# A change to a kernel

A Trainium2 kernel in raw Bass. Each change is traced through the code before it is run; then its result is given, and at the end why.

## The inputs

From the reference program:

~~~python
kernel_name = 'mk_vit_tower_d1_tok_img1024_r4_6f4315'
~~~

The reference program's inputs, by name, type and shape:

~~~text
x: float32 [64, 3, 96, 96]
L0_tok_W: float32 [256, 768]
L0_tok_b: float32 [256]
L0_tok_cls_token: float32 [1, 1, 256]
L0_tok_pos_embedding: float32 [1, 37, 256]
L0_attn_Wq: float32 [256, 256]
L0_attn_Wk: float32 [256, 256]
L0_attn_Wv: float32 [256, 256]
L0_attn_Wo: float32 [256, 256]
L0_attn_bo: float32 [256]
L0_ffn_router_w: float32 [64, 256]
L0_ffn_w_gate: float32 [64, 256, 192]
L0_ffn_w_up: float32 [64, 256, 192]
L0_ffn_w_down: float32 [64, 192, 256]
L0_ffn_ws_gate_up: float32 [256, 384]
L0_ffn_ws_down: float32 [192, 256]
~~~

## The kernel

This version passes the check below. Parts that the changes do not touch are left out, as marked.

~~~python
from contextlib import ExitStack
import concourse.bass as bass
from concourse import mybir
F32 = mybir.dt.float32
BF16 = mybir.dt.bfloat16
U32 = mybir.dt.uint32
I32 = mybir.dt.int32
ALU = mybir.AluOpType
ACT = mybir.ActivationFunctionType
AX = mybir.AxisListType.X
P = 128
BANK = 512
IMAGES, CH, SIDE, PATCH = 64, 3, 96, 16
PS = SIDE // PATCH
NP = PS * PS
S = NP + 1
D = 256
KD = D // P
H, HD = 16, 16
GI = 3
R = GI * S
# ... lines 22 to 27 stand in the diff
E, TOPK, F, CAP = 64, 8, 192, 128
FC, FP = 2, F // 2
SLOTS = E * CAP
ROW = D + E
NEG = -1e30
EPS = 1e-5
PAIR_ROWS = 2 * GI * CH * PS
PT_C = 2 * GI * S
HALF = 2
XCH = CH * HALF
RING = 20
EW = 2 * KD * F + FC * D
class Group:
    def __init__(self, b, c):
        self.q = 2 * b + c
        self.u = c % 2
        self.pair = b + c // 2
        last = isinstance(self.q, int) and self.q == GROUPS - 1
        self.images = IMAGES - GI * (GROUPS - 1) if last else GI
        self.rows = self.images * S
def vit_kernel(nc, x, W, b, cls, pos, Wq, Wk, Wv, Wo, bo, router_w, w_gate, w_up, w_down, ws_gate_up, ws_down, out):
    ctx = ExitStack()
    with ctx:
        def sb(name, shape, dt=F32):
            return ctx.enter_context(nc.sbuf_tensor(name, shape, dt))
        def sem(name):
            return ctx.enter_context(nc.semaphore(name))
# ... lines 55 to 58 left out
        before = sb("before", [P, R], BF16)
        ones = sb("ones", [P, R], BF16)
        headmask = sb("headmask", [P, HC])
        third = sb("third", [P, PC, PH])
        tri = sb("tri", [P, GI, S])
        causal = sb("causal", [P, S])
# ... lines 65 to 77 left out
        rT = sb("rT", [P, KD, E])
        wsgu = sb("wsgu", [P, KD, 2 * F])
        wsd = sb("wsd", [FP, FC, D])
        xraw = sb("xraw", [PAIR_ROWS, PATCH * SIDE])
        xw = sb("xw", [PAIR_ROWS, PS, PATCH * PATCH])
        pT = sb("pT", [P, XCH, PT_C])
        h = [sb(f"h{u}", [P, D]) for u in range(2)]
        hb = [sb(f"hb{u}", [P, D]) for u in range(2)]
        st1 = sb("st1", [P, 6])
        mv1 = sb("mv1", [P, 2])
        ve1 = sb("ve1", [P, 1])
        rs1 = sb("rs1", [P, 1])
        xn = sb("xn", [P, D])
        xnT = sb("xnT", [P, KD, GI, PH, S])
        qz = sb("qz", [P, KD, GI, R])
        kz = sb("kz", [P, KD, HC, R])
        vz = sb("vz", [R, GI, PC * PH, VW])
        sm = sb("sm", [P, H, S])
        mx = sb("mx", [P, H])
        sx = sb("sx", [P, H, S])
        prob = sb("prob", [P, H * S])
        probT = sb("probT", [P, PC, R])
        ctxsum = sb("ctxsum", [P, PC * PH, VW])
        rden = sb("rden", [P, H])
        cx = sb("cx", [P, H, HD])
        cxT = sb("cxT", [P, KD, R])
        h2 = [sb(f"h2{u}", [P, D]) for u in range(2)]
        st2 = sb("st2", [P, 6])
        mv2 = sb("mv2", [P, 2])
        ve2 = sb("ve2", [P, 1])
# ... lines 108 to 116 left out
        earlier = [sb(f"earlier{u}", [P, E], BF16) for u in range(2)]
# ... lines 118 to 133 left out
        xrow = [t.rearrange(dims)[:, c * ROW:(c + 1) * ROW] for t, dims in
                ((wT[:, :, :], "p a b -> p (a b)"), (kz[:, :, :, :], "p a b c -> p (a b c)")) for c in range(4)]
# ... lines 136 to 140 left out
        ps = ctx.enter_context(nc.psum_tensor("ps", [P, 8, BANK], F32))
# ... lines 142 to 159 left out
        wT_copied = sem("wT_copied")
        patches_turned = sem("patches_turned")
        patches_copied = sem("patches_copied")
        embedded = sem("embedded")
        h_ready = sem("h_ready")
        hb_ready = sem("hb_ready")
        ln1_stats = sem("ln1_stats")
        ln1_mean = sem("ln1_mean")
        ln1_var = sem("ln1_var")
        ln1_rstd = sem("ln1_rstd")
        xn_ready = sem("xn_ready")
        xn_turned = sem("xn_turned")
        xnT_ready = sem("xnT_ready")
# ... lines 173 to 185 stand in the diff
        sum_a = sem("sum_a")
        sum_b = sem("sum_b")
        sum_ready = sem("sum_ready")
        rden_ready = sem("rden_ready")
        cx_ready = sem("cx_ready")
        cx_turned = sem("cx_turned")
        cxT_ready = sem("cxT_ready")
        wo_done = sem("wo_done")
        h2_ready = sem("h2_ready")
        ln2_stats = sem("ln2_stats")
        ln2_mean = sem("ln2_mean")
        ln2_var = sem("ln2_var")
# ... lines 198 to 246 left out
        PAIRS = GROUPS // 2
        EPAIRS = E // 2
        def x_pair(pair, images):
            rows = images * CH * PS
# ... lines 251 to 266 left out
        def _(sp):
# ... lines 268 to 270 left out
            for i in range(GI):
                sp.dma_start(posb[S * i:S * i + S, :], pos[0, :, :]).then_inc(pos_landed, 16)
                sp.dma_start(posadd[S * i:S * i + 1, :], cls[0, :, :]).then_inc(pos_landed, 16)
                sp.dma_start(posadd[S * i + 1:S * i + S, :],
                             b.rearrange("(o d) -> o d", o=1).broadcast_to([NP, D])).then_inc(pos_landed, 16)
# ... lines 276 to 278 left out
            sp.dma_start(bo_sb[0:R, :], bo.rearrange("(o d) -> o d", o=1).broadcast_to([R, D])).then_inc(bo_landed, 16)
# ... lines 280 to 285 left out
            def load_x(pair, images=2 * GI):
                sp.wait_ge(x_sorted, pair)
                sp.dma_start(*x_pair(pair, images)).then_inc(x_landed, 16)
# ... lines 289 to 302 left out
            sp.dma_start(acc[1].rearrange("(a p) c -> p a c", p=FP),
                         zero[0:FP, 0:D].unsqueeze(1).broadcast_to([FP, (T + P) // FP, D])).then_inc(rows_cleared, 16)
# ... lines 305 to 319 left out
            for q in range(2 * PAIRS - 5, GROUPS):
# ... lines 321 to 342 left out
        def _(pool):
# ... lines 344 to 352 left out
            step(pool.memset(headmask[:, :], 1.0))
# ... lines 354 to 367 left out
            step(pool.affine_select(out=headmask[:, :], in_=headmask[:, :], compare_op=ALU.is_ge, fill=0.0, base=0,
                                    pattern=[[-HD, HC]], channel_multiplier=1))
            step(pool.affine_select(out=third[:, :, :], in_=third[:, :, :], compare_op=ALU.is_ge, fill=0.0, base=0,
                                    pattern=[[0, PC], [-S, PH]], channel_multiplier=1))
            step(pool.affine_select(out=tri[:, :, :], in_=tri[:, :, :], compare_op=ALU.is_ge, fill=NEG, base=0,
                                    pattern=[[-S, GI], [-1, S]], channel_multiplier=1))
            done()
            step(pool.affine_select(out=headmask[:, :], in_=headmask[:, :], compare_op=ALU.is_ge, fill=0.0,
                                    base=HD - 1, pattern=[[HD, HC]], channel_multiplier=-1))
            step(pool.affine_select(out=third[:, :, :], in_=third[:, :, :], compare_op=ALU.is_ge, fill=0.0,
                                    base=S - 1, pattern=[[0, PC], [S, PH]], channel_multiplier=-1))
# ... lines 379 to 382 left out
            def add_bo(g):
# ... lines 384 to 388 left out
                pool.tensor_tensor(hb[g.u][0:g.rows, :], h[g.u][0:g.rows, :], bo_sb[0:g.rows, :],
                                   ALU.add).then_inc(hb_ready, 1)
# ... lines 391 to 401 left out
            def turn(b, c):
                here = 2 * b + c
                known = isinstance(here, int)
                if not known or 0 <= here - 1 < GROUPS:
                    rstd(Group(b, c - 1), ve2, rs2, ln2_var, ln2_rstd)
                if not known or here + 1 < GROUPS:
# ... lines 408 to 410 left out
                if not known or 0 <= here - 2 < GROUPS:
                    if known and here == 2:
# ... lines 413 to 419 left out
            for i in range(GROUPS - 3, GROUPS + 2):
# ... lines 421 to 428 left out
            def add(c):
                pool.indirect_dma_start(
                    acc[c % 2], bass.IndirectOffsetOnAxis(ap=tok[c % 8][:, :].bitcast(U32), axis=0),
                    ysc[c % 4][:, :], None, compute_op=ALU.add,
                ).then_inc(added[c % 2], 16)
            def step_two(e, c):
                known = isinstance(e, int)
                u = (c - 1) % 2
                if not known or e >= 1:
                    pool.wait_ge(ysc_ready, e)
                if not known or e >= 3:
                    pool.wait_ge(added[u], 8 * (e - 1 - u))
                pool.wait_ge(tok_ready, e + 5 if not known else min(e + 5, E))
                if not known or e + 5 < E:
                    take_tok(e + 5, c + 5)
                if not known or e >= 1:
                    add(c - 1)
                if not known or e + 4 < E:
# ... lines 447 to 465 left out
        def _(act):
            def sort_x(pair, images):
                rows = images * CH * PS
# ... lines 469 to 471 left out
                nc.scalar.activation(xw[0:rows, :, :].rearrange("p w (i j) -> p w i j", i=PATCH),
                                     xraw[0:rows, :].rearrange("p (i w j) -> p w i j", i=PATCH, w=PS),
                                     ACT.Copy).then_inc(x_sorted, 1)
            sort_x(0, 2 * GI)
            for n in range(4):
                act.wait_ge(wT_turned, n + 1)
                if n < 3:
                    nc.scalar.activation(wT[:, 2 * n:2 * n + 2, :].rearrange("p a b -> p (a b)"),
                                         ps[:, n, 0:2 * D], ACT.Copy).then_inc(wT_copied, 1)
                else:
                    nc.scalar.activation(rT[:, :, :].rearrange("p a b -> p (a b)"), ps[:, n, 0:KD * E],
                                         ACT.Copy).then_inc(wT_copied, 1)
            def copy_patches(pair, n, images):
                half, w3 = n // 2, n % 2
                act.wait_ge(patches_turned, 4 * pair + n + 1)
                if not (isinstance(pair, int) and pair == 0):
                    act.wait_ge(embedded, 2 * pair)
                rows = images * CH * PS
                src = ps[:, 7, 0:3 * rows].rearrange("p (w b c r) -> p b c r w", w=3, b=images, c=CH)
                for c in range(CH):
                    dst = pT[:, c * HALF + half, :].rearrange("p (b s) -> p b s", s=S)[:, 0:images, 1:S].rearrange(
                        "p b (r w) -> p b r w", r=PS)
                    ins = nc.scalar.activation(dst[:, :, :, 3 * w3:3 * w3 + 3], src[:, :, c, :, :], ACT.Copy)
                ins.then_inc(patches_copied, 1)
            def copy_xnT(g):
                act.wait_ge(xn_turned, g.q + 1)
                if not (isinstance(g.q, int) and g.q == 0):
                    act.wait_ge(v_done, g.q)
                for k in range(KD):
                    src = ps[:, 1, k * R:k * R + g.rows].rearrange("p (i s) -> p i s", s=S)
                    ins = nc.scalar.activation(xnT[:, k, 0:g.images, :, :],
                                               src.unsqueeze(2).broadcast_to([P, g.images, PH, S]), ACT.Copy)
                ins.then_inc(xnT_ready, 1)
# ... lines 505 to 511 stand in the diff
                    dst = bass.AP(tensor=zero_diag.tensor, offset=zero_diag.offset,
# ... lines 513 to 519 stand in the diff
            def copy_cxT(g):
                act.wait_ge(cx_turned, g.q + 1)
                if not (isinstance(g.q, int) and g.q == 0):
                    act.wait_ge(wo_done, g.q)
                nc.scalar.activation(cxT[:, :, 0:g.rows], ps[:, 1, 0:KD * R].rearrange("p (k r) -> p k r", k=KD)[:, :, 0:g.rows],
                                     ACT.Copy).then_inc(cxT_ready, 1)
            def copy_xn2T(g):
                act.wait_ge(xn2_turned, g.q + 1)
                if not (isinstance(g.q, int) and g.q == 0):
# ... lines 529 to 540 stand in the diff
                    act.wait_ge(pv_done, g.q)
                a = ps[:, 2, 0:3 * R].rearrange("p (k r) -> p k r", k=3)
                z = ps[:, 3, 0:3 * R].rearrange("p (k r) -> p k r", k=3)
                nc.scalar.activation(probT[0:R, 0:3, 0:g.rows], a[0:R, :, 0:g.rows], ACT.Copy)
                nc.scalar.activation(probT[0:R, 3:5, 0:g.rows], z[0:R, 0:2, 0:g.rows], ACT.Copy)
                nc.scalar.activation(probT[0:S, 5, 0:g.rows], z[0:S, 2, 0:g.rows], ACT.Copy).then_inc(probT_ready, 1)
            def route_exp(g):
                act.wait_ge(shifted_ready, g.q + 1)
                if not (isinstance(g.q, int) and g.q == 0):
                    act.wait_ge(em_ready, g.q)
                nc.scalar.activation(ex[0:g.rows, :], shifted[0:g.rows, :], ACT.Exp).then_inc(ex_ready, 1)
            def shared_tanh(g):
# ... lines 553 to 555 left out
                nc.scalar.activation(th[:, :, 0:g.rows], ps[0:FP, 0, 0:2 * R].rearrange("p (k r) -> p k r", k=2)[:, :, 0:g.rows],
                                     ACT.Tanh, scale=0.5).then_inc(tanh_ready, 1)
            def turn(b, c):
                here = 2 * b + c
                known = isinstance(here, int)
                front = not known or here + 1 < GROUPS
                mid = not known or 0 <= here < GROUPS
                back = not known or 0 <= here - 1 < GROUPS
                pair = b + (c + 1) // 2
                images = 2 * GI
                if isinstance(pair, int):
                    images = min(images, IMAGES - 2 * GI * pair)
                turning = c % 2 == 1 and images > 0 and front
                if turning:
# ... lines 570 to 589 stand in the diff
                    sort_x(pair + 1, 2 * GI if not known else min(2 * GI, IMAGES - 2 * GI * (pair + 1)))
            act.wait_ge(consts_made, CONSTS)
            act.wait_ge(masks_made, 4)
            for i in range(-1, 3):
                turn(0, i)
            with act.Fori(1, PAIRS - 2) as b:
                turn(b, 1)
                turn(b, 2)
            for i in range(GROUPS - 3, GROUPS + 1):
                turn(0, i)
            def copy_xT(e, u):
                act.wait_ge(row_turned, e + 1)
                if not isinstance(e, int) or e >= 2:
                    act.wait_ge(e_gu_done, e - 1)
                nc.scalar.activation(xT[u][:, :, :].rearrange("p k r -> p (k r)"), ps[:, 2 + u, 0:KD * P],
                                     ACT.Copy).then_inc(xT_ready, 1)
# ... lines 606 to 610 left out
            def copy_hT(e, u):
# ... lines 612 to 614 left out
                nc.scalar.activation(hT[u][:, :, :].rearrange("p k r -> p (k r)"), ps[0:FP, 4 + u, 0:FC * P],
                                     ACT.Copy).then_inc(hT_ready, 1)
# ... lines 617 to 630 left out
        def _(pe):
# ... lines 632 to 644 left out
            def turn_patches(pair, n, images):
                half, w3 = n // 2, n % 2
                rows = images * CH * PS
                if n == 0:
                    pe.wait_ge(x_sorted, pair + 1)
                    if not (isinstance(pair, int) and pair < 1):
                        pe.wait_ge(res_ready, 2 * pair - 2)
                else:
                    pe.wait_ge(patches_copied, 4 * pair + n)
                for w in range(3):
                    ins = nc.tensor.transpose(ps[:, 7, w * rows:(w + 1) * rows],
                                              xw[0:rows, 3 * w3 + w, half * P:(half + 1) * P], ident[0:rows, 0:rows])
                ins.then_inc(patches_turned, 1)
# ... lines 658 to 675 left out
            def turn_xn(g):
                pe.wait_ge(xn_ready, g.q + 1)
                if not (isinstance(g.q, int) and g.q < 2):
                    pe.wait_ge(xn2T_ready, g.q - 1)
                elif g.q == 1:
                    pe.wait_ge(xnT_ready, 1)
                turn_two(g, xn, xn_turned)
            def project_qk(g):
                if isinstance(g.q, int) and g.q == 0:
                    pe.wait_ge(qk_landed, 32)
                pe.wait_ge(xnT_ready, g.q + 1)
                if not (isinstance(g.q, int) and g.q < 2):
# ... lines 688 to 693 stand in the diff
                                               xnT[:, k, 0:g.images, 0, :], start=(k == 0), stop=(k == KD - 1))
                ins.then_inc(qk_done, 1)
            def project_v(g):
                if isinstance(g.q, int) and g.q == 0:
                    pe.wait_ge(v_landed, 16)
                if not (isinstance(g.q, int) and g.q == 0):
                    pe.wait_ge(probT_ready, g.q)
                for i in range(g.images):
                    for k in range(KD):
                        ins = nc.tensor.matmul(ps[0:R, 2 + i // 2, (i % 2) * D:(i % 2 + 1) * D],
                                               xnT[:, k, i, :, :].rearrange("p a s -> p (a s)"), wv[:, k, :],
                                               start=(k == 0), stop=(k == KD - 1))
                ins.then_inc(v_done, 1)
            def scores(g, c):
# ... lines 708 to 722 stand in the diff
                    ins = nc.tensor.transpose(ps[0:cols, 2 + c // 3, (c % 3) * R:(c % 3) * R + g.rows],
                                              prob[0:g.rows, c * PH * S:c * PH * S + cols], ident[0:g.rows, 0:g.rows])
# ... lines 725 to 731 stand in the diff
                    ins = nc.tensor.matmul(
                        ps[0:g.rows, 5 + c // 3, 0:GI * 3 * wide].rearrange("p (i c w) -> p i c w", i=GI, c=3)[
                            :, 0:g.images, c % 3, :],
                        probT[0:rows, c, 0:g.rows],
                        vz[0:rows, 0:g.images, c * PH:(c + 1) * PH, :].rearrange("p i h d -> p i (h d)"),
                        start=True, stop=True)
                ins.then_inc(pv_done, 1)
            def turn_cx(g):
                pe.wait_ge(cx_ready, g.q + 1)
                if isinstance(g.q, int) and g.q == GROUPS - 1:
                    pe.wait_ge(xnT_ready, GROUPS)
                else:
# ... lines 744 to 754 left out
                ins.then_inc(wo_done, 1)
            def turn_xn2(g):
                pe.wait_ge(xn2_ready, g.q + 1)
                pe.wait_ge(cxT_ready, g.q + 1)
                turn_two(g, xs[g.u], xn2_turned)
            def route(g):
                pe.wait_ge(xn2T_ready, g.q + 1)
                pe.wait_ge(h2_ready, g.q + 1)
                for k in range(KD):
                    ins = nc.tensor.matmul(ps[0:g.rows, 4, 0:E], xn2T[:, k, 0:g.rows], rT[:, k, :],
                                           start=(k == 0), stop=(k == KD - 1))
                ins.then_inc(router_done, 1)
# ... lines 767 to 777 stand in the diff
                                               xn2T[:, k, 0:g.rows], start=(k == 0), stop=(k == KD - 1))
                ins.then_inc(gu_done, 1)
            def shared_down(g):
                pe.wait_ge(hs_ready, g.q + 1)
                pe.wait_ge(h_ready, min(g.q + 3, GROUPS) if isinstance(g.q, int) else g.q + 3)
                for j in range(FC):
                    ins = nc.tensor.matmul(ps[0:g.rows, 7, 0:D], hs[:, j, 0:g.rows], wsd[:, j, :],
                                           start=(j == 0), stop=(j == FC - 1))
                ins.then_inc(down_done, 1)
            def places(g):
                pe.wait_ge(chosen_ready, g.q + 1)
                pe.wait_ge(earlier_ready, g.q + 1)
# ... lines 790 to 794 left out
            def turn(b, c):
                here = 2 * b + c
                known = isinstance(here, int)
                front = not known or here + 1 < GROUPS
                mid = not known or 0 <= here < GROUPS
                back = not known or 0 <= here - 1 < GROUPS
                pair = b + (c + 1) // 2
                images = 2 * GI
                if isinstance(pair, int):
                    images = min(images, IMAGES - 2 * GI * pair)
                turning = c % 2 == 1 and images > 0 and front
                if turning:
# ... lines 807 to 844 stand in the diff
                turn(b, 1)
                turn(b, 2)
            for i in range(GROUPS - 3, GROUPS + 1):
                turn(0, i)
            pe.wait_ge(res_ready, GROUPS)
            pe.wait_ge(room_ready, GROUPS)
            def turn_rows(e, c, lap):
                pe.wait_ge(row_landed[c], 16 * (lap + 1))
                if not isinstance(e, int) or e >= 2:
                    pe.wait_ge(xT_ready, e - 1)
                for k in range(KD):
                    ins = nc.tensor.transpose(ps[:, 2 + c % 2, k * P:(k + 1) * P], xrow[c][:, k:D:KD], ident[:, :])
# ... lines 857 to 900 left out
        def _(dve):
# ... lines 902 to 908 left out
            for i in range(GI):
                V.tensor_copy(vz[:, i, :, HD], third[0:R, :, :].rearrange("p c r -> p (c r)")).then_inc(masks_made, 1)
            V.tensor_scalar(causal[:, :], tri[:, 0, :], third[:, 0, 0:1], None, ALU.mult).then_inc(dve_const, 1)
            for i in range(1, GI):
                dve.wait_ge(dve_const, i)
                V.scalar_tensor_tensor(out=causal[:, :], in0=tri[:, i, :], scalar=third[:, 0, i:i + 1],
                                       in1=causal[:, :], op0=ALU.mult, op1=ALU.add).then_inc(dve_const, 1)
            dve.wait_ge(pos_landed, 16 * 3 * GI)
            V.tensor_tensor(posb[0:R, :], posb[0:R, :], posadd[0:R, :], ALU.add).then_inc(masks_made, 1)
# ... lines 918 to 923 left out
            def norm(g, src, st, mv, ve, stats, mean, var):
# ... lines 925 to 929 left out
                V.tensor_scalar(ve[0:g.rows, :], mv[0:g.rows, 1:2], EPS, None, ALU.add).then_inc(var, 1)
            def tokens(g):
# ... lines 932 to 935 left out
                V.tensor_tensor(h[g.u][0:r, :], ps[0:r, 7, 0:D], posb[0:r, :], ALU.add).then_inc(h_ready, 1)
                dve.wait_ge(h_ready, g.q + 1)
                norm(g, h[g.u][0:r, :], st1, mv1, ve1, ln1_stats, ln1_mean, ln1_var)
            def normed(g):
# ... lines 940 to 942 left out
                    dve.wait_ge(xn_turned, g.q)
                V.tensor_scalar(xn[0:r, :], h[g.u][0:r, :], mv1[0:r, 0:1], rs1[0:r, 0:1], ALU.subtract,
                                ALU.mult).then_inc(xn_ready, 1)
            def copy_v(g):
                n = g.images
                dve.wait_ge(v_done, g.q + 1)
                if not (isinstance(g.q, int) and g.q == 0):
                    dve.wait_ge(pv_done, g.q)
                src = ps[0:R, 2:4, :].rearrange("p a b -> p (a b)")[:, 0:n * D].rearrange("p (i h d) -> p i h d", i=n, h=H)
                for i in range(n):
                    ins = V.tensor_tensor(vz[:, i, 0:H, 0:HD], src[:, i],
# ... lines 954 to 974 stand in the diff
                wide = PH * VW
                o = ps[0:r, 5:7, 0:3 * GI * wide].rearrange("p a (i w) -> p a i w", i=GI)
                s4 = ctxsum[0:r, :, :].rearrange("p (a w) d -> p a (w d)", a=2)
                V.tensor_scalar(s4, o[:, :, 0, :], third[0:r, 0, 0:1], None, ALU.mult).then_inc(sum_a, 1)
                for i in range(1, g.images):
                    dve.wait_ge((sum_a, sum_b)[i - 1], g.q + 1)
                    V.scalar_tensor_tensor(out=s4, in0=o[:, :, i, :], scalar=third[0:r, 0, i:i + 1], in1=s4,
                                           op0=ALU.mult, op1=ALU.add).then_inc((sum_b, sum_ready)[i - 1], 1)
                if g.images == 1:
                    dve.wait_ge(sum_a, g.q + 1)
                    V.tensor_copy(rden[0:r, 0:1], ctxsum[0:r, 0:1, 0]).then_inc(sum_ready, 1)
                dve.wait_ge(sum_ready, g.q + 1)
                V.reciprocal(rden[0:r, :], ctxsum[0:r, 0:H, HD]).then_inc(rden_ready, 1)
                dve.wait_ge(rden_ready, g.q + 1)
                if not (isinstance(g.q, int) and g.q == 0):
                    dve.wait_ge(cx_turned, g.q)
                V.tensor_tensor(cx[0:r, :, :], ctxsum[0:r, 0:H, 0:HD], rden[0:r, :].unsqueeze(2).broadcast_to([r, H, HD]),
                                ALU.mult).then_inc(cx_ready, 1)
            def residual(g):
                r = g.rows
                dve.wait_ge(wo_done, g.q + 1)
                dve.wait_ge(hb_ready, g.q + 1)
# ... lines 997 to 1002 stand in the diff
                if not (isinstance(g.q, int) and g.q < 2):
                    dve.wait_ge(row_stored[g.u], 16 * g.pair)
                dve.wait_ge(ln2_rstd, g.q + 1)
                V.tensor_scalar(xs[g.u][0:r, 0:D], h2[g.u][0:r, :], mv2[0:r, 0:1], rs2[0:r, 0:1], ALU.subtract,
                                ALU.mult).then_inc(xn2_ready, 1)
            def choose(g):
                r = g.rows
                dve.wait_ge(router_done, g.q + 1)
                V.tensor_copy(lg[0:r, :], ps[0:r, 4, 0:E]).then_inc(logits_ready, 1)
                constant_wait()
                dve.wait_ge(logits_ready, g.q + 1)
# ... lines 1014 to 1019 left out
                V.tensor_scalar(shifted[0:r, :], lg[0:r, :], top[0:r, 0:1], None, ALU.subtract).then_inc(shifted_ready, 1)
# ... lines 1021 to 1023 left out
                if not (isinstance(g.q, int) and g.q == GROUPS - 1):
                    if not (isinstance(g.q, int) and g.q == 0):
                        dve.wait_ge(places_done, g.q)
                    V.tensor_tensor(earlier[1 - g.u][0:R, :], earlier[g.u][0:R, :], chosen[g.u][0:R, :],
                                    ALU.add).then_inc(earlier_ready, 1)
            def weigh(g):
                r = g.rows
                dve.wait_ge(ex_ready, g.q + 1)
                V.tensor_tensor_reduce(em[0:r, :], ex[0:r, :], chosen[g.u][0:r, :], 1.0, 0.0, ALU.mult, ALU.add,
# ... lines 1033 to 1036 left out
                V.tensor_scalar(xs[g.u][0:r, D:D + E], em[0:r, :], wrec[0:r, 0:1], None, ALU.mult).then_inc(row_ready, 1)
            def place(g):
                r = g.rows
                dve.wait_ge(places_done, g.q + 1)
                V.scalar_tensor_tensor(out=room[0:r, :], in0=ps[0:r, 4, 0:E], scalar=float(-E), in1=base[0:r, :],
                                       op0=ALU.mult, op1=ALU.add)
                V.scalar_tensor_tensor(out=fits[0:r, :], in0=ps[0:r, 4, 0:E], scalar=float(CAP),
                                       in1=chosen[g.u][0:r, :], op0=ALU.is_lt, op1=ALU.mult).then_inc(room_ready, 1)
                dve.wait_ge(room_ready, g.q + 1)
                V.tensor_tensor(code[0:r, :], room[0:r, :], fits[0:r, :], ALU.mult).then_inc(code_ready, 1)
                constant_wait()
                dve.wait_ge(code_ready, g.q + 1)
                V.max(top2[0:r, :], code[0:r, :]).then_inc(top2_ready, 1)
                dve.wait_ge(top2_ready, g.q + 1)
                V.tensor_scalar(idx[g.u][0:r, :], top2[0:r, :], -1.0, float(SLOTS), ALU.mult, ALU.add).then_inc(idx_ready, 1)
            def shared_gate(g):
# ... lines 1053 to 1055 left out
                V.scalar_tensor_tensor(out=g1[:, :, 0:r], in0=th[:, :, 0:r], scalar=1.0, in1=gu[:, 0:2, 0:r],
                                       op0=ALU.add, op1=ALU.mult).then_inc(g1_ready, 1)
# ... lines 1058 to 1060 left out
                V.scalar_tensor_tensor(out=hs[:, :, 0:r], in0=g1[:, :, 0:r], scalar=0.5, in1=gu[:, 2:4, 0:r],
                                       op0=ALU.mult, op1=ALU.mult).then_inc(hs_ready, 1)
            def shared_add(g):
                r = g.rows
                dve.wait_ge(down_done, g.q + 1)
                if not (isinstance(g.q, int) and g.q < 2):
                    dve.wait_ge(res_stored[g.u], 16 * g.pair)
                V.tensor_tensor(res[g.u][0:r, :], ps[0:r, 7, 0:D], h2[g.u][0:r, :], ALU.add).then_inc(res_ready, 1)
            def turn(b, c):
                here = 2 * b + c
                known = isinstance(here, int)
                front = not known or here + 1 < GROUPS
# ... lines 1073 to 1083 stand in the diff
                    choose(Group(b, c - 1))
                if front:
                    normed(Group(b, c + 1))
# ... lines 1087 to 1102 stand in the diff
                if not isinstance(e, int) or e >= 2:
                    dve.wait_ge(hh_turned, e - 1)
                V.tensor_tensor(hh[u][:, :], sg[u][:, :], ps[:, u, F:2 * F], ALU.mult).then_inc(hh_ready, 1)
            def weighed(e, u, c):
                dve.wait_ge(e_down_done, e + 1)
                if not isinstance(e, int) or e >= 4:
                    dve.wait_ge(added[u], 8 * (e - u) - 16)
                V.tensor_scalar(ysc[c % 4][:, :], ps[:, 6 + u, 0:D], xrow[c][:, bass.ds(D + e, 1)], None,
                                ALU.mult).then_inc(ysc_ready, 1)
            def experts(m, first=False):
                for c in range(8):
                    e = 8 * m + c
# ... lines 1115 to 1121 left out
            for n in range(len(OUT_PARTS)):
                dve.wait_ge(sums_landed[n], 32)
                V.tensor_tensor(out_tile(0, n), out_tile(0, n), out_tile(1, n), ALU.add).then_inc(out_ready, 1)
# ... lines 1125 to 1127 left out
_OUTS = [((IMAGES, S, D), 'float32')]
# ... lines 1129 to 1146 left out
~~~

## The check

Each version is built for the chip and then run in the instruction-level simulator with its race detector on. The run must end, and the outputs must be finite and agree with the reference within bounds. A version can fail by a data race, a semaphore race, a deadlock, NaN or inf, wrong values, a read of memory that it has not written, or a refusal by the build. The simulator fills memory that was never written with NaN and refuses most reads of bytes that still belong to an earlier tile.

## Change 1, to the kernel above

~~~diff
--- before.py
+++ after.py
@@ -22,6 +22,7 @@
 GROUPS = -(-IMAGES // GI)
 T = IMAGES * S
 HC = H // KD
+HA = 5
 PH = 3
 PC = -(-H // PH)
 VW = HD + 1
@@ -173,13 +174,14 @@
         qk_done = sem("qk_done")
         q_ready = sem("q_ready")
         k_ready = sem("k_ready")
+        k_more_ready = sem("k_more_ready")
         v_done = sem("v_done")
         v_ready = sem("v_ready")
-        scores_done = sem("scores_done")
-        masked = sem("masked")
-        max_ready = sem("max_ready")
-        lowered = sem("lowered")
-        prob_ready = sem("prob_ready")
+        scores_done = [sem(f"scores_done{c}") for c in range(KD)]
+        masked = [sem(f"masked{c}") for c in range(KD)]
+        max_ready = [sem(f"max_ready{c}") for c in range(KD)]
+        lowered = [sem(f"lowered{c}") for c in range(KD)]
+        prob_ready = [sem(f"prob_ready{c}") for c in range(KD)]
         prob_turned = sem("prob_turned")
         probT_ready = sem("probT_ready")
         pv_done = sem("pv_done")
@@ -505,7 +507,7 @@
             def copy_q(g):
                 act.wait_ge(qk_done, g.q + 1)
                 if not (isinstance(g.q, int) and g.q == 0):
-                    act.wait_ge(scores_done, g.q)
+                    act.wait_ge(scores_done[1], g.q)
                 qk = ps[:, 0, 0:4 * R].rearrange("p (k r) -> p k r", k=4)
                 for c in range(KD):
                     zero_diag = qz[:, c, :, :].rearrange("p i r -> p (i r)")
@@ -513,7 +515,7 @@
                                   ap=[zero_diag.ap[0], [R + S, g.images], [1, S]])
                     ins = nc.scalar.activation(dst, qk[:, c, 0:g.rows].rearrange("p (i s) -> p i s", i=g.images), ACT.Copy)
                 ins.then_inc(q_ready, 1)
-                for hd in range(HC):
+                for hd in range(HA):
                     ins = nc.scalar.activation(kz[:, :, hd, 0:g.rows], qk[:, KD:2 * KD, 0:g.rows], ACT.Copy,
                                                scale=headmask[:, hd:hd + 1])
                 ins.then_inc(k_ready, 1)
@@ -529,12 +531,13 @@
                     act.wait_ge(gu_done, g.q)
                 nc.scalar.activation(xn2T[:, :, 0:g.rows], ps[:, 1, 0:KD * R].rearrange("p (k r) -> p k r", k=KD)[:, :, 0:g.rows],
                                      ACT.Copy).then_inc(xn2T_ready, 1)
-            def exp_probs(g):
-                act.wait_ge(lowered, g.q + 1)
+            def exp_probs(g, c):
+                act.wait_ge(lowered[c], g.q + 1)
                 if not (isinstance(g.q, int) and g.q == 0):
                     act.wait_ge(prob_turned, g.q)
-                nc.scalar.activation(prob[0:g.rows, :], sx[0:g.rows, :, :].rearrange("p h s -> p (h s)"), ACT.Exp,
-                                     scale=float(HD) ** -0.5).then_inc(prob_ready, 1)
+                nc.scalar.activation(prob[0:g.rows, c * HC * S:(c + 1) * HC * S],
+                                     sx[0:g.rows, c * HC:(c + 1) * HC, :].rearrange("p h s -> p (h s)"), ACT.Exp,
+                                     scale=float(HD) ** -0.5).then_inc(prob_ready[c], 1)
             def copy_probT(g):
                 act.wait_ge(prob_turned, g.q + 1)
                 if not (isinstance(g.q, int) and g.q == 0):
@@ -570,20 +573,25 @@
                     copy_patches(pair, 0, images)
                 if mid:
                     copy_q(Group(b, c))
+                if turning:
+                    copy_patches(pair, 1, images)
                 if back:
                     copy_cxT(Group(b, c - 1))
                 if turning:
-                    for n in range(1, 4):
-                        copy_patches(pair, n, images)
+                    copy_patches(pair, 2, images)
+                if mid:
+                    exp_probs(Group(b, c), 0)
+                if turning:
+                    copy_patches(pair, 3, images)
+                if mid:
+                    exp_probs(Group(b, c), 1)
                 if back:
                     copy_xn2T(Group(b, c - 1))
                 if mid:
-                    exp_probs(Group(b, c))
+                    copy_probT(Group(b, c))
                 if back:
                     shared_tanh(Group(b, c - 1))
                     route_exp(Group(b, c - 1))
-                if mid:
-                    copy_probT(Group(b, c))
                 if front:
                     copy_xnT(Group(b, c + 1))
                 if c % 2 == 0 and (not known or 2 * pair + 2 < GROUPS):
@@ -688,6 +696,7 @@
                     pe.wait_ge(hs_ready, g.q - 1)
                 elif g.q == 1:
                     pe.wait_ge(k_ready, 1)
+                    pe.wait_ge(k_more_ready, 1)
                 for c in range(2 * KD):
                     for k in range(KD):
                         ins = nc.tensor.matmul(ps[:, 0, c * R:c * R + g.rows], wqk[:, k, c * P:(c + 1) * P],
@@ -708,15 +717,16 @@
                 if c == 0:
                     pe.wait_ge(q_ready, g.q + 1)
                     pe.wait_ge(k_ready, g.q + 1)
+                    pe.wait_ge(k_more_ready, g.q + 1)
                     if not (isinstance(g.q, int) and g.q == 0):
                         pe.wait_ge(sum_ready, g.q)
                 for i in range(g.images):
                     ins = nc.tensor.matmul(ps[0:g.rows, 5 + c, 0:HC * S], qz[:, c, i, 0:g.rows],
                                            kz[:, c, :, S * i:S * i + S], start=(i == 0), stop=(i == g.images - 1))
-                if c == 1:
-                    ins.then_inc(scores_done, 1)
+                ins.then_inc(scores_done[c], 1)
             def turn_probs(g):
-                pe.wait_ge(prob_ready, g.q + 1)
+                for c in range(KD):
+                    pe.wait_ge(prob_ready[c], g.q + 1)
                 pe.wait_ge(v_ready, g.q + 1)
                 for c in range(PC):
                     cols = min(PH * S, H * S - c * PH * S)
@@ -725,7 +735,8 @@
                 ins.then_inc(prob_turned, 1)
             def context(g):
                 pe.wait_ge(probT_ready, g.q + 1)
-                pe.wait_ge(masked, g.q + 1)
+                for c in range(KD):
+                    pe.wait_ge(masked[c], g.q + 1)
                 for c in range(PC):
                     rows = min(PH * S, H * S - c * PH * S)
                     wide = PH * VW
@@ -767,11 +778,9 @@
             def shared_up(g):
                 if isinstance(g.q, int) and g.q == 0:
                     pe.wait_ge(shared_landed, 32)
-                if isinstance(g.q, int) and g.q == GROUPS - 1:
-                    pe.wait_ge(k_ready, GROUPS)
-                else:
-                    pe.wait_ge(k_ready, g.q + 2)
-                    pe.wait_ge(q_ready, g.q + 2)
+                behind = GROUPS if isinstance(g.q, int) and g.q == GROUPS - 1 else g.q + 2
+                pe.wait_ge(k_ready, behind)
+                pe.wait_ge(k_more_ready, behind)
                 for j in range(2 * FC):
                     for k in range(KD):
                         ins = nc.tensor.matmul(ps[0:FP, 0, j * R:j * R + g.rows], wsgu[:, k, j * FP:(j + 1) * FP],
@@ -807,38 +816,38 @@
                     turn_patches(pair, 0, images)
                 if mid:
                     project_qk(Group(b, c))
+                if turning:
+                    turn_patches(pair, 1, images)
+                if mid:
+                    project_v(Group(b, c))
                 if back:
                     turn_cx(Group(b, c - 1))
                 if turning:
-                    turn_patches(pair, 1, images)
-                if mid:
-                    project_v(Group(b, c))
-                if turning:
                     turn_patches(pair, 2, images)
+                if mid:
+                    scores(Group(b, c), 0)
                 if back:
                     project_o(Group(b, c - 1))
-                if mid:
-                    scores(Group(b, c), 0)
                 if turning:
                     turn_patches(pair, 3, images)
                 if mid:
                     scores(Group(b, c), 1)
-                if back:
-                    turn_xn2(Group(b, c - 1))
                 if front:
                     embed(Group(b, c + 1))
                 if back:
+                    turn_xn2(Group(b, c - 1))
+                if mid:
+                    turn_probs(Group(b, c))
+                if back:
                     route(Group(b, c - 1))
                     shared_up(Group(b, c - 1))
                 if mid:
-                    turn_probs(Group(b, c))
+                    context(Group(b, c))
                 if front:
                     turn_xn(Group(b, c + 1))
                 if back:
                     shared_down(Group(b, c - 1))
                     places(Group(b, c - 1))
-                if mid:
-                    context(Group(b, c))
             for i in range(-1, 3):
                 turn(0, i)
             with pe.Fori(1, PAIRS - 2) as b:
@@ -954,21 +963,27 @@
                                           third[0:R, :, :].rearrange("p c r -> p (c r)")[:, 0:H].unsqueeze(2).broadcast_to([R, H, HD]),
                                           ALU.mult)
                 ins.then_inc(v_ready, 1)
-            def softmax(g):
+            def more_keys(g):
+                dve.wait_ge(qk_done, g.q + 1)
+                if not (isinstance(g.q, int) and g.q == 0):
+                    dve.wait_ge(scores_done[1], g.q)
+                k = ps[:, 0, KD * R:2 * KD * R].rearrange("p (k r) -> p k r", k=KD)
+                for hd in range(HA, HC):
+                    ins = V.tensor_scalar(kz[:, :, hd, 0:g.rows], k[:, :, 0:g.rows], headmask[:, hd:hd + 1], None, ALU.mult)
+                ins.then_inc(k_more_ready, 1)
+            def softmax(g, c):
                 r = g.rows
-                dve.wait_ge(scores_done, g.q + 1)
-                for c in range(KD):
-                    ins = V.tensor_tensor(sm[0:r, c * HC:(c + 1) * HC, :],
-                                          ps[0:r, 5 + c, 0:HC * S].rearrange("p (h s) -> p h s", h=HC),
-                                          causal[0:r, :].unsqueeze(1).broadcast_to([r, HC, S]), ALU.add)
-                ins.then_inc(masked, 1)
-                dve.wait_ge(masked, g.q + 1)
-                V.tensor_reduce(mx[0:r, :], sm[0:r, :, :], AX, ALU.max).then_inc(max_ready, 1)
-                dve.wait_ge(max_ready, g.q + 1)
-                if not (isinstance(g.q, int) and g.q == 0):
-                    dve.wait_ge(prob_ready, g.q)
-                V.tensor_tensor(sx[0:r, :, :], sm[0:r, :, :], mx[0:r, :].unsqueeze(2).broadcast_to([r, H, S]),
-                                ALU.subtract).then_inc(lowered, 1)
+                hs_c = slice(c * HC, (c + 1) * HC)
+                dve.wait_ge(scores_done[c], g.q + 1)
+                V.tensor_tensor(sm[0:r, hs_c, :], ps[0:r, 5 + c, 0:HC * S].rearrange("p (h s) -> p h s", h=HC),
+                                causal[0:r, :].unsqueeze(1).broadcast_to([r, HC, S]), ALU.add).then_inc(masked[c], 1)
+                dve.wait_ge(masked[c], g.q + 1)
+                V.tensor_reduce(mx[0:r, hs_c], sm[0:r, hs_c, :], AX, ALU.max).then_inc(max_ready[c], 1)
+                dve.wait_ge(max_ready[c], g.q + 1)
+                if not (isinstance(g.q, int) and g.q == 0):
+                    dve.wait_ge(prob_ready[c], g.q)
+                V.tensor_tensor(sx[0:r, hs_c, :], sm[0:r, hs_c, :], mx[0:r, hs_c].unsqueeze(2).broadcast_to([r, HC, S]),
+                                ALU.subtract).then_inc(lowered[c], 1)
             def gather_context(g):
                 r = g.rows
                 dve.wait_ge(pv_done, g.q + 1)
@@ -997,6 +1012,8 @@
                 V.tensor_tensor(h2[g.u][0:r, :], ps[0:r, 4, 0:D], hb[g.u][0:r, :], ALU.add).then_inc(h2_ready, 1)
                 dve.wait_ge(h2_ready, g.q + 1)
                 norm(g, h2[g.u][0:r, :], st2, mv2, ve2, ln2_stats, ln2_mean, ln2_var)
+            def normed_two(g):
+                r = g.rows
                 if not (isinstance(g.q, int) and g.q < 2):
                     dve.wait_ge(scattered[g.u], 16 * TOPK * g.pair)
                 V.tensor_scalar(number[g.u][:, :], number[g.u][:, :], 2.0 * R, None, ALU.add).then_inc(number_ready, 1)
@@ -1073,11 +1090,18 @@
                 mid = not known or 0 <= here < GROUPS
                 back = not known or 0 <= here - 1 < GROUPS
                 if mid:
+                    more_keys(Group(b, c))
+                if not known or 0 <= here - 2 < GROUPS:
+                    place(Group(b, c - 2))
+                if mid:
                     copy_v(Group(b, c))
+                    softmax(Group(b, c), 0)
                 if back:
                     residual(Group(b, c - 1))
                 if mid:
-                    softmax(Group(b, c))
+                    softmax(Group(b, c), 1)
+                if back:
+                    normed_two(Group(b, c - 1))
                 if front:
                     tokens(Group(b, c + 1))
                 if back:
@@ -1087,16 +1111,16 @@
                 if back:
                     shared_gate(Group(b, c - 1))
                     weigh(Group(b, c - 1))
+                if mid:
+                    gather_context(Group(b, c))
+                if back:
                     shared_add(Group(b, c - 1))
-                    place(Group(b, c - 1))
-                if mid:
-                    gather_context(Group(b, c))
             for i in range(-1, 3):
                 turn(0, i)
             with dve.Fori(1, PAIRS - 2) as b:
                 turn(b, 1)
                 turn(b, 2)
-            for i in range(GROUPS - 3, GROUPS + 1):
+            for i in range(GROUPS - 3, GROUPS + 2):
                 turn(0, i)
             def hidden(e, u):
                 dve.wait_ge(silu_ready, e + 1)
~~~

### Trace

1. Hunks in order.
- `HA = 5`, with `HC = 8`, `KD = 2`, `R = 111`.
- New `k_more_ready`; `scores_done`, `masked`, `max_ready`, `lowered`, `prob_ready` become pairs indexed by c.
- `copy_q` waits on `scores_done[1]`; ScalarE writes `kz` heads 0..4 only, reading bank 0.
- `exp_probs(g, c)`: half of `sx` into half of `prob`.
- ACT `turn` reordered; `copy_probT` moves before `shared_tanh`.
- `project_qk`, q = 1: adds `k_more_ready >= 1`.
- `scores`: adds `k_more_ready`; one increment per c (banks 5, 6).
- `turn_probs`, `context`: wait on both halves.
- `shared_up`: waits on `k_ready`, `k_more_ready`; drops `q_ready`.
- PE `turn` reordered: `embed`, `turn_probs`, `context` earlier.
- New `more_keys` on VectorE: reads bank 0, writes `kz` heads 5..7; `softmax(g, c)`.
- `residual` split, with `normed_two`.
- DVE `turn`: `place` one turn later (bank 4), `gather_context` before `shared_add`; tail loop to `GROUPS + 2`.

2. Bank 0 after `project_qk`. The matmuls write `ps[:, 0, c * R:c * R + g.rows]` for c = 0..3, columns 0..443, then `qk_done` rises. ACT: `act.wait_ge(qk_done, g.q + 1)`, then reads `qk[:, c, 0:g.rows]` (columns 0..221) twice and `qk[:, KD:2 * KD, 0:g.rows]` (columns 222..443) five times. DVE: `dve.wait_ge(qk_done, g.q + 1)`, then reads `k = ps[:, 0, KD * R:2 * KD * R]` (columns 222..443) three times. Both use all 128 partitions, so all four quadrants of bank 0.

Does anything order the two readers? For q = 0: ACT's turn -1 holds `copy_patches(0, 0..3)` and `copy_xnT(0)`; turn 0 opens with `copy_q(0)`, whose only wait is `qk_done >= 1`. DVE's turn -1 holds `tokens(0)` and `normed(0)`; turn 0 opens with `more_keys(0)`, whose only wait is also `qk_done >= 1`. `more_keys` has no wait on `q_ready` or `k_ready`, and `copy_q` has none on `k_more_ready`. Both engines are idle on the same increment and start together.

For q = 5 and q = 21 the waits are `qk_done >= q + 1` and `scores_done[1] >= q` on both sides, again identical and both raised by TensorE. The Trainium skill, "PSUM — Partial Sum Buffer", states that two different engines on one bank and quadrant at the same time raise the collision error, a ScalarE read with a VectorE read included, whatever the columns, and that colliding readers mostly get wrong data. This pair is an unordered PSUM bank conflict in every group, first in group 0.

3. `kz` contents. ACT writes heads 0..4, DVE heads 5..7, disjoint bytes; `scores` at c = 0 awaits both `k_ready` and `k_more_ready` at q + 1. Overwrite is held by `scores_done[1] >= q`; the Trainium skill, "TensorE: Matmul & The Clock Gate", states that matmuls complete in program order, so this covers c = 0. The operands of `more_keys` are one PSUM tensor and one fp32 SBUF pointer scalar: legal. `headmask` is made by Pool; DVE's wait for it lies in lines 902 to 908, left out.

4. Reuse of bank 0 by TensorE. `shared_up(q)` awaits both key semaphores at q + 2 (22 for q = 21). `q_ready` is dropped, but the q copies precede the k copies on ScalarE, whose queue the PSUM page gives as strict FIFO; that orders issue, and whether `k_ready` alone marks the q reads complete, the Trainium skill does not say. A second path exists: `scores(q+1, 0)` awaits `q_ready >= q + 2` and stands before `shared_up(q)` in the PE turn. For q = 21, `scores(21, 0)` awaited `q_ready >= 22` a turn earlier. Closed. `project_qk(q)` awaits `hs_ready >= q - 1`, after `shared_up(q-2)`, which awaited both key semaphores at q.

5. Banks 5 and 6. `softmax(g, 0)` reads bank 5 while `scores(g, 1)` writes bank 6: different banks. `context` awaits both `masked`. `scores(q, 0)` awaits `sum_ready >= q`, and `scores(q, 1)` follows it. `gather_context(q)` follows `softmax(q, 1)` on the same engine. No conflict here.

6. `sx` and `prob`. `lowered[c]` gates the exp, `prob_ready[c] >= q` gates the next write of that half of `sx`, `prob_turned >= q` gates the overwrite of `prob`. Columns 0..295 and 296..591 cover `H * S = 592`. Each semaphore has one increment per group, so every count is unambiguous.

7. Bank 4 with the late `place`. PE turn t: `project_o(t-1)`, `route(t-1)`, `places(t-1)`. `place(t-1)` now reads bank 4 in DVE turn t + 1, and `project_o(t)` writes it in PE turn t + 1. Is the write held? Before `project_o(t)` come `scores(t+1, 0)` with `k_more_ready >= t + 2`, but `more_keys(t+1)` precedes `place(t-1)` on DVE, so that does not cover it. The waits of `project_o` are in lines 744 to 754, left out; the point stays open. A wait there on `room_ready` would not cycle, since `place(t-1)` itself awaits from PE only `places(t-1)` of turn t, and `more_keys(t+1)` before it needs `project_qk(t+1)`, which precedes `project_o(t)` on PE.

8. Banks 2 and 3. `project_v(q)` awaits `probT_ready >= q`; `turn_probs` awaits `v_ready`; `copy_v` awaits `pv_done >= q`. Unchanged and sufficient. Bank 1: `turn_xn(t+1)` awaits `xn2T_ready >= t`, raised by `copy_xn2T(t-1)` in the same turn; `turn_xn2` awaits `cxT_ready`.

9. Cycles, odd turn t. ACT `copy_patches 1`, `copy_cxT(t-1)`, `copy_patches 2`, exp 0, `copy_patches 3` match PE `turn_patches 1`, `turn_cx`, `turn_patches 2`, `scores 0`, `turn_patches 3`. `residual(t-1)` needs `project_o(t-1)`, which precedes `scores(t, 1)`. `turn_xn2(t-1)` needs `normed_two(t-1)`, after `softmax(t, 1)`, whose scores are issued earlier. `shared_down(t-1)` needs `h_ready >= t + 2` from `tokens(t+1)`, after `embed(t+1)`. `gather_context(t)` needs `context(t)`, which needs `copy_probT(t)`, placed after `copy_xn2T(t-1)`; all precede. `turn_patches(pair, 0)` at t = 2·pair − 1 needs `res_ready >= 2·pair − 2`, from `shared_add(t-2)` in turn t − 1. The waits of `embed` and Pool's turn are left out. The printed waits form no cycle.

10. Tail. DVE's static turns -1..2, loop 3..18, then 19..23. `place(q)` runs in turn q + 2, so q = 0..21 gives `room_ready = 22`, meeting `pe.wait_ge(room_ready, GROUPS)`. In turn 23, `front`, `mid` and `back` are false. In the loop `Group(b, -1)` has `u = 1`, `pair = b - 1`, right for q = 2b − 1. `chosen[g.u]` read by `place(t-2)` is rewritten by `choose(t)` in turn t + 1, after `place(t-2)` has awaited `room_ready` on the instruction that reads it.

11. Weighing. The conflict of step 2 has no ordering line in any group and both readers are released by one increment in group 0, before any `place` or `project_o`. The bank 4 question of step 7 is only possible and comes later, and is also a race in kind. The forecast is a data race: ScalarE's `copy_q` and VectorE's `more_keys` reading PSUM bank 0 together. The remaining doubt is whether the detector reports a read against a read.

Verdict before the run: it fails with a data race (chance of passing: 14 in 100).

### Result

The version failed with a data race.

~~~text
PsumBankConflict: PSUM bank conflict (core 0): Activation READ(ps) and the earlier DVE READ(ps) both use PSUM bank 0, partitions 0-31, and nothing orders them: the earlier instruction is DVE instruction #19 and engine Activation is only synchronized with DVE instructions through #16.
Prior Instruction I-3032 : DVE TensorScalarPtr out=[dt.float32@kz_set+777:[[1776, 128], [888, 2], [1, 111]]] in=[dt.float32@ps_set+222:[[4096, 128], [1, 222]], dt.float32@headmask_set+7:[[8, 128], [1, 1]]] op0=AluOpType.mult reverse0=False op1=AluOpType.bypass reverse1=False apply_transpose=False is_tensor_scalar_addr=False is_scalar_tensor_tensor=False is_tensor_tensor_scan=False negate_second_output=False  update:S[k_more_ready]++1
Current Instruction I-1045 : ACT Activation wait:S[qk_done]>=1 out=[dt.float32@qz_set:[[666, 128], [148, 3], [1, 37]]] in=[dt.float32@ps_set:[[4096, 128], [1, 111]], 0, 1, 0] func=ActivationFunctionType.Copy 
~~~

## Trying a fix

Step 2 found this fault: the DVE read at `ps_set+222` with `headmask_set+7` is `more_keys`, and the Activation read with `wait:S[qk_done]>=1` is `copy_q`. A repair can order both readers of bank 0; awaiting `k_ready` in `more_keys` follows all the ScalarE reads.

~~~diff
--- before.py
+++ after.py
@@ -965,4 +965,5 @@
                 ins.then_inc(v_ready, 1)
             def more_keys(g):
+                dve.wait_ge(k_ready, g.q + 1)
                 dve.wait_ge(qk_done, g.q + 1)
                 if not (isinstance(g.q, int) and g.q == 0):
~~~

`k_ready` rises on the last bank 0 read of `copy_q`, so VectorE's reads follow it; the next ScalarE reads of bank 0 come after `shared_up`, which awaits `k_more_ready`, or `project_qk`. `copy_q(t)` needs nothing from VectorE's turn t, so no cycle appears. The remaining risk is bank 4: `place(t-2)` beside `project_o(t-1)`, whose waits are left out. A `room_ready` wait there is likely. Chance of passing: 74 in 100.

The patched version passed the check.

The run confirms that ordering the two readers removes the conflict and that the patched version passes; it was not run on a chip. The patch cures the fault and keeps the split of the heads. It gives up the overlap of the key copies: VectorE's three start after ScalarE's five. A wait on `k_more_ready` at the head of `copy_q` would give the reverse order; it was not run. The forecast guessed at `project_o`'s left-out waits, which the pass does not show.

## Why change 1 failed

The rule, given by the PSUM page that step 2 names and applied by the message, is that two engines on one bank and quadrant at the same time collide, two reads at disjoint columns included. Before the change ScalarE alone read this result, so no second reader existed. A chip could be harmed too wherever the two reads overlap in time (not run): that page reports a collision error and mostly wrong data for the readers.

The trace in hindsight. Step 2 decided it, by the real cause, and its columns and counts hold. The result settles step 11's doubt: the detector reports a read against a read. Steps 3, 7 and 9 rested on left-out lines (the `headmask` wait, `project_o`, `embed`, Pool's turn). The bank 4 question of step 7 was likely no second fault for the checker: the patched version leaves the late `place` unchanged, and the new wait stands before it, so lines not printed likely order it; that pass settles nothing about the chip.

To carry over. When a change splits the evacuation of one PSUM bank between ScalarE and VectorE, check that, where both touch one 32-partition quadrant, one reader's accesses are ordered after the other's completion, by a wait on its semaphore or through a chain of waits. A shared wait on the matmul's semaphore releases both at once, and disjoint columns of one bank and quadrant do not separate them.
